# A change to a kernel

A Trainium2 kernel in raw Bass. Each change is traced through the code before it is run; then its result is given, and at the end why.

## The inputs

From the reference program:

~~~python
kernel_name = 'mk_cond_resid_d2_seqx_r4_9ea1a3'
_drawn_inputs = setup_inputs
def setup_inputs(seed: int=0):
    np.random.seed(seed)
    _w = jnp.asarray
    def _rec_inputs():
        import jax
        import jax.numpy as jnp
        _rk = jax.random.key(seed)
        x = -7.109e-05 + 0.9999 * jax.random.normal(jax.random.fold_in(_rk, 1), (8, 256, 1024), jnp.float32)
        _lenS = 256 - jax.random.randint(jax.random.fold_in(_rk, 7), (8,), 0, max(1, 256 // 4) + 1, jnp.int32)
        _lenS2 = 256 - jax.random.randint(jax.random.fold_in(_rk, 8), (8,), 0, max(1, 256 // 4) + 1, jnp.int32)
        itok_B_1_14 = jax.random.randint(jax.random.fold_in(_rk, 11), (8,), 1, 15, jnp.int32)
        itok_B_0_7 = jax.random.randint(jax.random.fold_in(_rk, 12), (8,), 0, 8, jnp.int32)
        return (x, itok_B_1_14, itok_B_0_7)
    x, itok_B_1_14, itok_B_0_7 = _rec_inputs()
    def _L0_cond_setup():
        import jax, jax.numpy as jnp
        import numpy as np
        B, S, D_IN = (8, 512, 1024)
        A, D_OUT = (16, 1024)
        key = jax.random.key(seed)
        k1, k2, k3 = jax.random.split(key, 3)
        x = jax.random.normal(k1, (B, S, D_IN), dtype=jnp.float32)
        weight = jax.random.normal(k2, (A, D_OUT, D_IN), dtype=jnp.float32) * 0.02
        adapter_ids = jax.random.randint(k3, (B,), 0, A, dtype=jnp.int64)
        return {'x': x, 'weight': weight, 'adapter_ids': adapter_ids}
    _L0_cond_all = _L0_cond_setup()
    _L0_cond_in = {k: v for k, v in _L0_cond_all.items() if k in ('weight',)}
    del _L0_cond_all
    def _L1_cond_setup():
        import jax, jax.numpy as jnp
        import numpy as np
        TOP_K = 2
        LANG_BIAS = 5.0
        SCALING = 32.0 / 16.0
        LANGUAGE_PAD_ID = -1
        key = jax.random.key(seed)
        ks = jax.random.split(key, 6)
        B, T, D, O, E, R = (4, 512, 1024, 1024, 8, 16)
        x = jax.random.normal(ks[0], (B, T, D), dtype=jnp.float32)
        language_ids = jax.random.randint(ks[1], (B,), 0, E).astype(jnp.int64)
        W = jax.random.normal(ks[2], (O, D), dtype=jnp.float32) * (1.0 / np.sqrt(D))
        Wr = jax.random.normal(ks[3], (E, D), dtype=jnp.float32) * (1.0 / np.sqrt(D))
        A = jax.random.normal(ks[4], (E, R, D), dtype=jnp.float32) * (1.0 / np.sqrt(D))
        Bm = jax.random.normal(ks[5], (O, R), dtype=jnp.float32) * 0.0
        Bm = jnp.broadcast_to(Bm, (E, O, R)) + jax.random.normal(ks[5], (E, O, R), dtype=jnp.float32) * 0.02
        return {'x': x, 'language_ids': language_ids, 'W': W, 'Wr': Wr, 'A': A, 'B': Bm}
    _L1_cond_all = _L1_cond_setup()
    _L1_cond_in = {k: v for k, v in _L1_cond_all.items() if k in ('W', 'Wr', 'A', 'B')}
    del _L1_cond_all
    return {'x': x, 'itok_B_1_14': itok_B_1_14, 'itok_B_0_7': itok_B_0_7, 'L0_cond_weight': _L0_cond_in['weight'], 'L1_cond_W': _L1_cond_in['W'], 'L1_cond_Wr': _L1_cond_in['Wr'], 'L1_cond_A': _L1_cond_in['A'], 'L1_cond_B': _L1_cond_in['B']}
def setup_inputs(seed=0):
    import zlib
    import numpy as np
    out = dict(_drawn_inputs(seed))
    spreads = {}
    factors = {'L1_cond_Wr': 2.95}
    for name, (base, spread) in spreads.items():
        noise = np.random.default_rng([zlib.crc32(name.encode()), seed]).standard_normal(out[name].shape)
        drawn = base * np.exp(spread * noise) if base else spread * noise
        out[name] = jnp.asarray(drawn.astype(out[name].dtype))
    for name, factor in factors.items():
        out[name] = (out[name] * factor).astype(out[name].dtype)
    return out
~~~

## The kernel

This version passes the check below.

~~~python
from contextlib import ExitStack
import concourse.bass as bass
from concourse import mybir
F32 = mybir.dt.float32
F32R = mybir.dt.float32r
BF16 = mybir.dt.bfloat16
I32 = mybir.dt.int32
U32 = mybir.dt.uint32
ALU = mybir.AluOpType
ACT = mybir.ActivationFunctionType
P = 128
NB = 8
TOK = 256
D = 1024
K = D // P
OT = D // P
NE = 8
R = 16
ER = NE * R
NT = TOK // P
LANG_BIAS = 5.0
OUT_N = [256, 384, 384]
ROW = D + ER + NE
TURN = OUT_N[0]
AR = ER + NE
H = ROW // 2
Q = H // 2
KC = K // 2
HK = KC * P
RING = 6
XP = 4
COLD = 8
WARM = 6
ASIS = 2
STEPS = 9
B11, B21, B22, T1, T2, T3, T4 = range(7)
B12 = T4
PLAIN = 1
A11, A12, A22 = range(3)
S2, S3, S1, S4 = range(4)
A21 = S4
CD, CX, CC, CB = 0, 2, 4, 6
PRODUCTS = ["P1", "P2", "P6", "P7", "P4", "P5", "P3"]
SNAPS = ["s1", "u2", "u3", "p5"]
def diagonal(k):
    at = (ROW - TURN + k * P) if k * P < TURN else (AR + k * P - TURN)
    if at + P <= H:
        return [(0, at, 0, P)]
    if at >= H:
        return [(1, at - H, 0, P)]
    return [(0, at, 0, H - at), (1, 0, H - at, P - H + at)]
def build(nc, xT, adapter_ids, lang_ids, w_adapt, w_res, b_lora, out):
    with ExitStack() as ctx:
        def sb(name, shape, dt=F32):
            return ctx.enter_context(nc.sbuf_tensor(name, shape, dt))
        def sb_two(name, shape, dt, other, other_shape, other_dt):
            at = (nc.sbuf_base + 31) // 32 * 32
            first = sb(name, shape, dt)
            return first, nc.alloc_sbuf_tensor_at(other, other_shape, other_dt, offset=at)
        def sem(name):
            return ctx.enter_context(nc.semaphore(name))
        w_at, w_hl, w_raw = [], [], []
        for i in range(7):
            w_at.append((nc.sbuf_base + 31) // 32 * 32)
            both = sb_two(f"w_hl{i}", [P, KC, 2, H], F32R, f"w_raw{i}", [P, KC, 2, H], F32)
            w_hl.append(both[0])
            w_raw.append(both[1])
        b_hl, b_raw = sb_two("b_hl", [P, 2, D], F32R, "b_raw", [P, 2, D], F32)
        a_hl, a_raw = sb_two("a_hl", [P, RING, 2, HK], F32R, "a_raw", [P, RING, 2, HK], F32)
        early_hl, early_raw = zip(*((nc.alloc_sbuf_tensor_at(f"early_hl{i}", [P, 4, 2, HK], F32R, offset=at),
                                     nc.alloc_sbuf_tensor_at(f"early_raw{i}", [P, 4, 2, HK], F32, offset=at))
                                    for i, at in enumerate(w_at[T1:T4])))
        x_hl, s_hl = sb_two("x_hl", [P, K, 2, TOK], F32R, "s_hl", [P, 4, 2, KC, P], F32R)
        x_raw = sb("x_raw", [P, K, TOK])
        y_hl = sb("y_hl", [P, 3, 2, KC, P], F32R)
        out_sb = sb("out_sb", [P, NT, ROW])
        ident = sb("ident", [P, P])
        iota8 = sb("iota8", [P, NE])
        lang_sb = sb("lang_sb", [P, NB], I32)
        bias = sb("bias", [P, NB * NE])
        logits = sb("logits", [P, NE])
        top = sb("top", [P, 8])
        top_at = sb("top_at", [P, 8], U32)
        spare = sb("spare", [P, 1])
        e2 = sb("e2", [P, 1])
        half = sb("half", [P, 1])
        p1 = sb("p1", [P, 1])
        p2 = sb("p2", [P, 1])
        g1 = sb("g1", [P, NE])
        g2 = sb("g2", [P, NE])
        gate = sb("gate", [P, NE])
        hgT_hl = sb("hgT_hl", [P, NT, 2, P], F32R)
        ps = ctx.enter_context(nc.psum_tensor("ps", [P, 8, 512], F32))
        lang_in = sem("lang_in")
        x_in = [sem(f"x_in{i}") for i in range(XP)]
        a_in = [sem(f"a_in{i}") for i in range(RING)]
        first_in = [sem(f"first_in{i}") for i in range(2)]
        early_in = [sem(f"early_in{i}") for i in range(2 * OT - RING)]
        w_in = [sem(f"w_in{k}") for k in range(K)]
        b_in = sem("b_in")
        zeros_set = sem("zeros_set")
        consts = sem("consts")
        bias_done = sem("bias_done")
        w_diag = sem("w_diag")
        w_high = sem("w_high")
        w_split = sem("w_split")
        b_high = sem("b_high")
        b_split = sem("b_split")
        t_sum = [sem(f"t_sum{i}") for i in range(4)]
        t_high = [sem(f"t_high{i}") for i in range(4)]
        t_split = [sem(f"t_split{i}") for i in range(4)]
        x_high = sem("x_high")
        x_split = sem("x_split")
        a_high = sem("a_high")
        a_split = sem("a_split")
        half_done = sem("half_done")
        y_part = sem("y_part")
        y_sum = sem("y_sum")
        y_high = sem("y_high")
        y_split = sem("y_split")
        a21_high = sem("a21_high")
        a21_split = sem("a21_split")
        b12_used = sem("b12_used")
        a21_used = sem("a21_used")
        h_done = sem("h_done")
        s_sum = sem("s_sum")
        s_high = sem("s_high")
        s_split = sem("s_split")
        product = sem("product")
        snap = sem("snap")
        hg_sum = sem("hg_sum")
        step = sem("step")
        exp_done = sem("exp_done")
        hg_done = sem("hg_done")
        hgT_done = sem("hgT_done")
        hgT_high = sem("hgT_high")
        hgT_split = sem("hgT_split")
        lora_done = sem("lora_done")
        evac_plain = sem("evac_plain")
        evac = sem("evac")
        stored = [sem(f"stored{t}") for t in range(NT)]
        def products_by(b, name, run):
            return (b - PLAIN) * 14 + PRODUCTS.index(name) * 2 + run + 1
        def snaps_by(b, name, run):
            return (b - PLAIN) * 8 + SNAPS.index(name) * 2 + run + 1
        def wait_evac(engine, b, piece):
            if 0 <= b < PLAIN:
                engine.wait_ge(evac_plain, b * 8 + piece + 1)
            elif b >= PLAIN:
                engine.wait_ge(evac, (b - PLAIN) * 8 + piece + 1)
        def banks(b):
            return [at + run for at in ((CC, CX, CB, CD) if b < PLAIN else (CD, CB, CC, CX)) for run in range(2)]
        def wait_bank(engine, b, bank):
            if b >= 0:
                wait_evac(engine, b, banks(b).index(bank))
        def stage1_bank(o):
            return (CD, CD + 1, CB, CB + 1)[o % 4]
        def h_bank(b, t):
            return banks(b)[4 * t]
        def result(b, piece):
            skip = AR if piece % 4 == 0 else 0
            return banks(b)[piece], slice(skip, Q), piece // 4, slice((piece % 4) * Q + skip, (piece % 4 + 1) * Q)
        def ring(b, m):
            return m if b == 0 else RING + (b - 1) * 2 * OT + m
        def half_row(b, m, tensors, early):
            if b == 0 and m >= RING:
                return early[(m - RING) // 4][:, (m - RING) % 4]
            return tensors[:, ring(b, m) % RING]
        def plain_operand(k, side):
            return ((B11, B12) if k < KC else (B21, B22))[side]
        def y_of(side, t):
            return x_raw[:, side * KC:(side + 1) * KC, t * P:(t + 1) * P]
        def diagonals(k):
            return sum(len(diagonal(j)) for j in range(k + 1))
        def splits(k):
            return k + 1 if k < KC else 2 * (k + 1) - KC
        def half_of(op, h):
            return 1 - h if op == T4 else h
        def load_first_x(engine, i):
            ks = slice(i * K // XP, (i + 1) * K // XP)
            engine.dma_start(x_raw[:, ks, :], xT[0, :, ks, :]).then_inc(x_in[i], 16)
        S_AT = {S1: (1, 1), S2: (0, 0), S3: (0, 1), S4: (1, 0)}
        block = ctx.enter_context(nc.Block())
        @block.sync
        def _(sp):
            def adapter(b):
                return sp.value_load(adapter_ids[0:1, bass.ds(b, 1)], min_val=0, max_val=w_adapt.shape[0] - 1)
            def load_x(b):
                if b == 1:
                    sp.wait_ge(a21_split, 1)
                    sp.wait_ge(b12_used, 1)
                else:
                    sp.wait_ge(s_split, (b - PLAIN) * 4)
                for i in range(XP):
                    ks = slice(i * K // XP, (i + 1) * K // XP)
                    sp.dma_start(x_raw[:, ks, :], xT[b, :, ks, :]).then_inc(x_in[i], 16)
            def load_a(b, a_id, m):
                g = ring(b, m)
                if b == 0 and m >= RING:
                    landed = early_in[m - RING]
                else:
                    landed = a_in[g % RING]
                    if g >= 2 * RING:
                        sp.wait_ge(half_done, g - 2 * RING + 2 * OT + 1)
                    elif g >= RING:
                        sp.wait_ge(half_done, g - RING + 1)
                at = slice(m % 2 * HK, (m % 2 + 1) * HK)
                sp.dma_start(half_row(b, m, a_raw, early_raw)[:, 1, :], w_adapt[a_id, m // 2, :, at]).then_inc(landed, 16)
            def load_half(to, k, side, landed):
                if side == 0:
                    sp.dma_start(to, w_res[k, :, TURN:TURN + H]).then_inc(landed, 16)
                else:
                    sp.dma_start(to[:, 0:ROW - TURN - H], w_res[k, :, TURN + H:ROW]).then_inc(landed, 16)
                    sp.dma_start(to[:, ROW - TURN - H:H], w_res[k, :, 0:TURN]).then_inc(landed, 16)
            def load_w(k):
                for side in range(2):
                    load_half(w_raw[plain_operand(k, side)][:, k % KC, 1, :], k, side, w_in[k])
            def load_b():
                sp.dma_start(b_raw[:, 1, 0:D - TURN], b_lora[:, TURN:D]).then_inc(b_in, 16)
                sp.dma_start(b_raw[:, 1, D - TURN:D], b_lora[:, 0:TURN]).then_inc(b_in, 16)
            def store(b, t, part):
                rows = slice(t * P, (t + 1) * P)
                if part == 0:
                    wait_evac(sp, b, 4 * t + 3)
                    sp.dma_start(out[b, rows, TURN:D], out_sb[:, t, AR:AR + D - TURN]).then_inc(stored[t], 16)
                else:
                    sp.dma_start(out[b, rows, 0:TURN], out_sb[:, t, ROW - TURN:ROW]).then_inc(stored[t], 16)
            a_id = adapter(0)
            for i in range(2):
                at = slice(i * HK // 2, (i + 1) * HK // 2)
                sp.dma_start(a_raw[:, 0, 1, at], w_adapt[a_id, 0, :, at]).then_inc(first_in[i], 16)
            for i in range(XP // 2, XP):
                load_first_x(sp, i)
            for m in range(1, 10):
                load_a(0, a_id, m)
            sp.dma_start(lang_sb[:], lang_ids).then_inc(lang_in, 16)
            for m in range(10, 2 * OT, 2):
                load_w((m - 10) // 2)
                load_a(0, a_id, m)
                load_a(0, a_id, m + 1)
            for k in range(3, K):
                load_w(k)
            a_id = adapter(1)
            load_b()
            for m in range(RING):
                load_a(1, a_id, m)
            load_x(1)
            a_next = adapter(2)
            for b in range(1, NB):
                for m in range(RING, 2 * OT):
                    load_a(b, a_id, m)
                    at = m - RING
                    if at in (0, 2, 4, 6):
                        store(b - 1, at // 4, at // 2 % 2)
                if b + 1 < NB:
                    a_id = a_next
                    for m in range(RING):
                        load_a(b + 1, a_id, m)
                    load_x(b + 1)
                    if b + 2 < NB:
                        a_next = adapter(b + 2)
            for t in range(NT):
                store(NB - 1, t, 0)
                store(NB - 1, t, 1)
            for t in range(NT):
                sp.wait_ge(stored[t], 32 * NB)
        @block.gpsimd
        def _(pool):
            iota_be = out_sb[:, 1, 0:NB * NE]
            nc.gpsimd.memset(ident[:], 0.0).then_inc(consts, 1)
            pool.wait_ge(consts, 1)
            nc.gpsimd.affine_select(out=ident[:], in_=ident[:], compare_op=ALU.not_equal, fill=1.0, base=0,
                                    pattern=[[-1, P]], channel_multiplier=1).then_inc(consts, 1)
            nc.gpsimd.iota(iota8[:], pattern=[[1, NE]], base=0, channel_multiplier=0,
                           allow_small_or_imprecise_dtypes=True).then_inc(consts, 1)
            nc.gpsimd.iota(iota_be, pattern=[[0, NB], [1, NE]], base=0, channel_multiplier=0,
                           allow_small_or_imprecise_dtypes=True).then_inc(consts, 1)
            pool.wait_ge(consts, 4)
            for k in range(K):
                pool.wait_ge(w_in[k], 48)
                for side, at, first, n in diagonal(k):
                    to = w_raw[plain_operand(k, side)][:, k % KC, 1, at:at + n]
                    nc.gpsimd.tensor_tensor(to, to, ident[:, first:first + n], ALU.add).then_inc(w_diag, 1)
        @block.scalar
        def _(act):
            def high_x(b, i):
                act.wait_ge(x_in[i], 16 * b + 16)
                if b == 1:
                    act.wait_ge(half_done, b * 2 * OT)
                    if i == A21:
                        act.wait_ge(a21_used, 1)
                elif b > 0:
                    act.wait_ge(product, products_by(b - 1, {S2: "P6", S3: "P7", S1: "P5", S4: "P3"}[i], 1))
                ks = slice(i * K // XP, (i + 1) * K // XP)
                nc.scalar.copy(x_hl[:, ks, 0, :], x_raw[:, ks, :]).then_inc(x_high, 1)
            def high_a(b, m):
                if b == 0 and m >= RING:
                    act.wait_ge(early_in[m - RING], 16)
                else:
                    g = ring(b, m)
                    act.wait_ge(a_in[g % RING], 16 * (g // RING + (0 if g % RING == 0 else 1)))
                nc.scalar.copy(half_row(b, m, a_hl, early_hl)[:, 0, :],
                               half_row(b, m, a_raw, early_raw)[:, 1, :]).then_inc(a_high, 1)
            def high_y(b, o):
                act.wait_ge(y_sum, b * OT + o + 1)
                if o < KC:
                    nc.scalar.copy(y_hl[:, A11, 0, o, :], x_raw[:, o, 0:P]).then_inc(y_high, 1)
                else:
                    nc.scalar.copy(y_hl[:, A12:A22 + 1, 0, o - KC, :],
                                   x_raw[:, o, :].rearrange("p (t n) -> p t n", t=NT)).then_inc(y_high, 1)
            def high_w(k):
                act.wait_ge(w_in[k], 48)
                act.wait_ge(w_diag, diagonals(k))
                for op in ((B11,) if k < KC else (B21, B22)):
                    nc.scalar.copy(w_hl[op][:, k % KC, 0, :], w_raw[op][:, k % KC, 1, :]).then_inc(w_high, 1)
            def high_b():
                act.wait_ge(b_in, 32)
                nc.scalar.copy(b_hl[:, 0, :], b_raw[:, 1, :]).then_inc(b_high, 1)
            def high_t(op, k):
                act.wait_ge(t_sum[op - T1], k + 1)
                if op == T4:
                    act.wait_ge(b12_used, 1)
                    act.wait_ge(t_sum[T1 - T1], k + 1)
                    act.wait_ge(t_sum[T3 - T1], k + 1)
                nc.scalar.copy(w_hl[op][:, k, half_of(op, 0), :],
                               w_raw[op][:, k, half_of(op, 1), :]).then_inc(t_high[op - T1], 1)
            def high_a21(b):
                act.wait_ge(half_done, (b + 1) * 2 * OT)
                act.wait_ge(y_sum, (b + 1) * OT)
                nc.scalar.copy(s_hl[:, A21, 0], y_of(0, 1)).then_inc(a21_high, 1)
            def high_s(b, s):
                act.wait_ge(s_sum, (b - PLAIN) * 4 + {S1: 1, S3: 2, S2: 3, S4: 4}[s])
                nc.scalar.copy(s_hl[:, s, 0], y_of(*S_AT[s])).then_inc(s_high, 1)
            def snapshot(b, name, run):
                after, bank, t, col = {"s1": ("P1", CX, 0, 0), "u2": ("P6", CX, 0, H),
                                       "u3": ("P7", CX, 1, 0), "p5": ("P5", CB, 1, H)}[name]
                act.wait_ge(product, products_by(b, after, run))
                act.wait_ge(stored[t], 32 * b)
                col += run * Q
                nc.scalar.copy(out_sb[:, t, col:col + Q], ps[:, bank + run, 0:Q]).then_inc(snap, 1)
            def weight_of_second(b, t):
                act.wait_ge(step, STEPS * (b * NT + t) + 2)
                nc.scalar.activation(e2[:], top[:, 0:1], ACT.Exp, bias=top[:, 1:2],
                                     scale=-1.0).then_inc(exp_done, 1)
            def high_hgT(b, t):
                act.wait_ge(hgT_done, b * NT + t + 1)
                nc.scalar.copy(hgT_hl[:, t, 0, :], ps[:, h_bank(b, t), Q:Q + P]).then_inc(hgT_high, 1)
            def plain_result(b, piece):
                bank, cols, t, to = result(b, piece)
                if b > 0:
                    act.wait_ge(stored[t], 32 * b)
                act.wait_ge(lora_done, b * 8 + piece + 1)
                nc.scalar.copy(out_sb[:, t, to], ps[:, bank, cols]).then_inc(evac_plain, 1)
            def stage1(b):
                for o in range(OT):
                    if b == 0:
                        for m in (2 * o + RING + 2, 2 * o + RING + 3):
                            if m < 2 * OT:
                                high_a(b, m)
                        high_y(b, o)
                        if o >= 2:
                            high_w(o - 2)
                        continue
                    m = 2 * o + 4
                    if RING <= m < 2 * OT:
                        high_a(b, m)
                    high_y(b, o)
                    if RING <= m < 2 * OT:
                        high_a(b, m + 1)
                    if b == PLAIN:
                        high_t(T3 if o < KC else T2, o % KC)
                        if o >= KC:
                            high_t(T4, o - KC)
            def stage2_first():
                high_a21(0)
                for k in range(OT - 2, K):
                    high_w(k)
                high_b()
                for i in range(XP - 1):
                    high_x(1, i)
                for m in range(RING):
                    high_a(1, m)
                high_x(1, XP - 1)
                weight_of_second(0, 0)
                high_hgT(0, 0)
                weight_of_second(0, 1)
                for piece in range(2):
                    plain_result(0, piece)
                high_hgT(0, 1)
                for piece in range(2, 8):
                    plain_result(0, piece)
            def stage2(b):
                more = b + 1 < NB
                snapshot(b, "s1", 0)
                snapshot(b, "s1", 1)
                for s in (S2, S3, S1, S4):
                    high_s(b, s)
                if b == PLAIN:
                    for k in range(KC):
                        high_t(T1, k)
                snapshot(b, "u2", 0)
                weight_of_second(b, 0)
                snapshot(b, "u2", 1)
                if more:
                    high_a(b + 1, 0)
                    high_a(b + 1, 1)
                snapshot(b, "u3", 0)
                if more:
                    high_a(b + 1, 2)
                    high_a(b + 1, 3)
                snapshot(b, "u3", 1)
                high_hgT(b, 0)
                if more:
                    high_x(b + 1, S2)
                    high_x(b + 1, S3)
                weight_of_second(b, 1)
                if more:
                    high_a(b + 1, 4)
                    high_a(b + 1, 5)
                snapshot(b, "p5", 0)
                snapshot(b, "p5", 1)
                if more:
                    high_x(b + 1, S1)
                high_hgT(b, 1)
                if more:
                    high_x(b + 1, S4)
            for i in range(XP // 2):
                load_first_x(act, i)
            for i in range(XP):
                high_x(0, i)
            for m in range(ASIS, RING + 2):
                high_a(0, m)
            for b in range(NB):
                stage1(b)
                if b == 0:
                    stage2_first()
                else:
                    stage2(b)
        @block.vector
        def _(dve):
            def low(to, raw, high):
                return nc.vector.tensor_tensor(to, raw, high.bitcast(F32), ALU.subtract)
            def low_x(b, i):
                ks = slice(i * K // XP, (i + 1) * K // XP)
                dve.wait_ge(x_high, b * XP + i + 1)
                low(x_hl[:, ks, 1, :], x_raw[:, ks, :], x_hl[:, ks, 0, :]).then_inc(x_split, 1)
            def low_a(b, m):
                dve.wait_ge(a_high, b * 2 * OT + m + 1 - ASIS)
                hl = half_row(b, m, a_hl, early_hl)
                low(hl[:, 1, :], half_row(b, m, a_raw, early_raw)[:, 1, :], hl[:, 0, :]).then_inc(a_split, 1)
            def sum_y(b, o):
                dve.wait_ge(half_done, b * 2 * OT + 2 * o + 2)
                if b == 0 and o == 0:
                    dve.wait_ge(x_split, XP)
                y = x_raw[:, o, :]
                if b <= PLAIN:
                    nc.vector.tensor_tensor(y, ps[:, stage1_bank(o), 0:TOK], y, ALU.add).then_inc(y_sum, 1)
                else:
                    nc.vector.tensor_tensor(y, ps[:, stage1_bank(o), 0:TOK], y, ALU.add).then_inc(y_part, 1)
                    dve.wait_ge(y_part, (b - PLAIN - 1) * OT + o + 1)
                    nc.vector.tensor_tensor(y, ps[:, stage1_bank(o), TOK:2 * TOK], y, ALU.add).then_inc(y_sum, 1)
            def low_y(b, o):
                dve.wait_ge(y_high, b * OT + o + 1)
                if o < KC:
                    low(y_hl[:, A11, 1, o, :], x_raw[:, o, 0:P], y_hl[:, A11, 0, o, :]).then_inc(y_split, 1)
                else:
                    low(y_hl[:, A12:A22 + 1, 1, o - KC, :], x_raw[:, o, :].rearrange("p (t n) -> p t n", t=NT),
                        y_hl[:, A12:A22 + 1, 0, o - KC, :]).then_inc(y_split, 1)
            def low_w(k):
                for op in ((B11,) if k < KC else (B21, B22)):
                    dve.wait_ge(w_high, splits(k) - (op == B21))
                    if op == B11:
                        dve.wait_ge(t_sum[T1 - T1], k + 1)
                    elif op == B21:
                        dve.wait_ge(t_sum[T4 - T1], k - KC + 1)
                    else:
                        dve.wait_ge(t_sum[T2 - T1], k - KC + 1)
                        dve.wait_ge(t_sum[T3 - T1], k - KC + 1)
                    low(w_hl[op][:, k % KC, 1, :], w_raw[op][:, k % KC, 1, :],
                        w_hl[op][:, k % KC, 0, :]).then_inc(w_split, 1)
            def sum_t1(k):
                dve.wait_ge(half_done, RING + min(k + 2, 4))
                dve.wait_ge(w_diag, diagonals(k))
                nc.vector.tensor_tensor(w_raw[T1][:, k, 1, :], w_raw[B12][:, k, 1, :], w_raw[B11][:, k, 1, :],
                                        ALU.subtract).then_inc(t_sum[T1 - T1], 1)
            def sums_t(k):
                dve.wait_ge(half_done, 2 * OT)
                dve.wait_ge(w_diag, diagonals(k + KC))
                b12, b21, b22, t1, t2, t3 = (w_raw[op][:, k, 1, :] for op in (B12, B21, B22, T1, T2, T3))
                nc.vector.tensor_tensor(t3, b22, b12, ALU.subtract).then_inc(t_sum[T3 - T1], 1)
                dve.wait_ge(t_sum[T1 - T1], k + 1)
                nc.vector.tensor_tensor(t2, b22, t1, ALU.subtract).then_inc(t_sum[T2 - T1], 1)
                dve.wait_ge(t_sum[T2 - T1], k + 1)
                nc.vector.tensor_tensor(w_raw[T4][:, k, half_of(T4, 1), :], b21, t2,
                                        ALU.subtract).then_inc(t_sum[T4 - T1], 1)
            def low_b():
                dve.wait_ge(b_high, 1)
                low(b_hl[:, 1, :], b_raw[:, 1, :], b_hl[:, 0, :]).then_inc(b_split, 1)
            def low_t(op, k):
                dve.wait_ge(t_high[op - T1], k + 1)
                if op == T1:
                    dve.wait_ge(t_sum[T2 - T1], k + 1)
                if op == T2:
                    dve.wait_ge(t_sum[T4 - T1], k + 1)
                low(w_hl[op][:, k, half_of(op, 1), :], w_raw[op][:, k, half_of(op, 1), :],
                    w_hl[op][:, k, half_of(op, 0), :]).then_inc(t_split[op - T1], 1)
            def low_a21(b):
                dve.wait_ge(a21_high, b + 1)
                low(s_hl[:, A21, 1], y_of(0, 1), s_hl[:, A21, 0]).then_inc(a21_split, 1)
            def sums_of_y(b):
                a11, a12, a21, a22 = y_of(0, 0), y_of(1, 0), y_of(0, 1), y_of(1, 1)
                n = (b - PLAIN) * 4
                dve.wait_ge(y_split, (b + 1) * OT)
                nc.vector.tensor_tensor(a22, a21, a22, ALU.add).then_inc(s_sum, 1)
                dve.wait_ge(s_sum, n + 1)
                nc.vector.tensor_tensor(a21, a11, a21, ALU.subtract).then_inc(s_sum, 1)
                dve.wait_ge(s_sum, n + 2)
                nc.vector.tensor_tensor(a11, a22, a11, ALU.subtract).then_inc(s_sum, 1)
                dve.wait_ge(s_sum, n + 3)
                nc.vector.tensor_tensor(a12, a12, a11, ALU.subtract).then_inc(s_sum, 1)
            def low_s(b, s):
                dve.wait_ge(s_high, (b - PLAIN) * 4 + s + 1)
                low(s_hl[:, s, 1], y_of(*S_AT[s]), s_hl[:, s, 0]).then_inc(s_split, 1)
            def gates(b, t):
                base = STEPS * (b * NT + t)
                bank = h_bank(b, t)
                if b < PLAIN:
                    dve.wait_ge(h_done, t + 1)
                    h = ps[:, bank, 0:AR]
                else:
                    name, before = (("s1", "P2"), ("u3", "P4"))[t]
                    dve.wait_ge(snap, snaps_by(b, name, 0))
                    dve.wait_ge(product, products_by(b, before, 0))
                    h = out_sb[:, t, 0:AR]
                    nc.vector.tensor_tensor(h, ps[:, bank, 0:AR], h, ALU.add).then_inc(hg_sum, 1)
                    dve.wait_ge(hg_sum, (b - PLAIN) * NT + t + 1)
                nc.vector.tensor_tensor(logits[:], h[:, ER:AR], bias[:, b * NE:(b + 1) * NE],
                                        ALU.add).then_inc(step, 1)
                dve.wait_ge(step, base + 1)
                nc.vector.memset(spare[:], 0.0)
                nc.vector.max(top[:], logits[:]).then_inc(step, 1)
                dve.wait_ge(step, base + 2)
                nc.vector.memset(spare[:], 0.0)
                nc.vector.max_index(top_at[:], top[:], logits[:]).then_inc(step, 1)
                dve.wait_ge(exp_done, b * NT + t + 1)
                nc.vector.tensor_scalar(half[:], e2[:], 1.0, 0.5, ALU.add, ALU.mult).then_inc(step, 1)
                dve.wait_ge(step, base + 4)
                nc.vector.reciprocal(p1[:], half[:]).then_inc(step, 1)
                dve.wait_ge(step, base + 5)
                nc.vector.tensor_tensor(p2[:], p1[:], e2[:], ALU.mult).then_inc(step, 1)
                nc.vector.scalar_tensor_tensor(out=g1[:], in0=iota8[:], scalar=top_at[:, 0:1],
                                               in1=p1[:].to_broadcast([P, NE]), op0=ALU.is_equal,
                                               op1=ALU.mult).then_inc(step, 1)
                dve.wait_ge(step, base + 6)
                nc.vector.scalar_tensor_tensor(out=g2[:], in0=iota8[:], scalar=top_at[:, 1:2],
                                               in1=p2[:].to_broadcast([P, NE]), op0=ALU.is_equal,
                                               op1=ALU.mult).then_inc(step, 1)
                dve.wait_ge(step, base + 8)
                nc.vector.tensor_tensor(gate[:], g1[:], g2[:], ALU.add).then_inc(step, 1)
                dve.wait_ge(step, base + 9)
                nc.vector.tensor_tensor(out_sb[:, t, 0:ER].rearrange("p (e r) -> p e r", e=NE),
                                        h[:, 0:ER].rearrange("p (e r) -> p e r", e=NE),
                                        gate[:].rearrange("p (e r) -> p e r", r=1).to_broadcast([P, NE, R]),
                                        ALU.mult).then_inc(hg_done, 1)
            def low_hgT(b, t):
                dve.wait_ge(hgT_high, b * NT + t + 1)
                low(hgT_hl[:, t, 1, :], ps[:, h_bank(b, t), Q:Q + P], hgT_hl[:, t, 0, :]).then_inc(hgT_split, 1)
            def finish(b, piece):
                bank, cols, t, to = result(b, piece)
                dve.wait_ge(lora_done, b * 8 + piece + 1)
                nc.vector.tensor_tensor(out_sb[:, t, to], ps[:, bank, cols], out_sb[:, t, to],
                                        ALU.add).then_inc(evac, 1)
            def language_bias():
                dve.wait_ge(consts, 4)
                dve.wait_ge(lang_in, 16)
                nc.vector.tensor_tensor(bias[:].rearrange("p (b e) -> p b e", b=NB),
                                        out_sb[:, 1, 0:NB * NE].rearrange("p (b e) -> p b e", b=NB),
                                        lang_sb[:].rearrange("p (b e) -> p b e", e=1).to_broadcast([P, NB, NE]),
                                        ALU.is_equal).then_inc(bias_done, 1)
                dve.wait_ge(bias_done, 1)
                nc.vector.tensor_scalar(bias[:], bias[:], LANG_BIAS, None, ALU.mult).then_inc(bias_done, 1)
                dve.wait_ge(bias_done, 2)
            def stage1(b):
                for o in range(OT):
                    if b == 0:
                        for m in (2 * o + RING + 2, 2 * o + RING + 3):
                            if m < 2 * OT:
                                low_a(b, m)
                    sum_y(b, o)
                    if b > 0:
                        for m in (2 * o + 4, 2 * o + 5):
                            if RING <= m < 2 * OT:
                                low_a(b, m)
                    low_y(b, o)
                    if b == 0 and o == 2:
                        language_bias()
                    if b == 0 and o >= KC - 1 and o < 2 * KC - 1:
                        sum_t1(o - KC + 1)
                        low_w(o - KC + 1)
                    if b == PLAIN:
                        low_t(T3 if o < KC else T2, o % KC)
            def stage2_first():
                sums_t(0)
                low_w(KC)
                low_a21(0)
                for k in range(1, KC):
                    sums_t(k)
                    low_w(k + KC)
                low_b()
                for i in range(XP - 1):
                    low_x(1, i)
                gates(0, 0)
                low_a(1, 0)
                low_a(1, 1)
                low_hgT(0, 0)
                gates(0, 1)
                low_x(1, XP - 1)
                low_a(1, 2)
                low_hgT(0, 1)
                for m in range(3, RING):
                    low_a(1, m)
            def stage2(b):
                more = b + 1 < NB
                sums_of_y(b)
                for s in (S2, S3, S1, S4):
                    low_s(b, s)
                if b == PLAIN:
                    for k in range(KC):
                        low_t(T4, k)
                gates(b, 0)
                if b == PLAIN:
                    for k in range(KC):
                        low_t(T1, k)
                if more:
                    for m in range(4):
                        low_a(b + 1, m)
                low_hgT(b, 0)
                if more:
                    low_x(b + 1, S2)
                    low_x(b + 1, S3)
                gates(b, 1)
                if more:
                    low_a(b + 1, 4)
                    low_a(b + 1, 5)
                    low_x(b + 1, S1)
                low_hgT(b, 1)
                finish(b, 0)
                if more:
                    low_x(b + 1, S4)
                for piece in range(1, 8):
                    finish(b, piece)
            nc.vector.memset(out_sb[:, 0, 0:TOK], 0.0).then_inc(zeros_set, 1)
            for i in range(XP):
                low_x(0, i)
            for m in range(ASIS, RING + 2):
                low_a(0, m)
            for b in range(NB):
                stage1(b)
                if b == 0:
                    stage2_first()
                else:
                    stage2(b)
        @block.tensor
        def _(pe):
            def stage1(b):
                for o in range(OT):
                    bank = ps[:, stage1_bank(o), :]
                    if o >= 4:
                        pe.wait_ge(y_sum, b * OT + o - 3)
                    else:
                        wait_bank(pe, b - 1, stage1_bank(o))
                    for k in range(K):
                        m = 2 * o + k // KC
                        if b == 0 and o == 0:
                            if k < KC and k % 2 == 0:
                                pe.wait_ge(first_in[k // 2], 16)
                            elif k == KC:
                                pe.wait_ge(a_in[1], 16)
                            if k % (K // XP) == 0:
                                pe.wait_ge(x_in[k // (K // XP)], 16)
                            last = nc.tensor.matmul(bank[:, 0:TOK], a_raw[:, m, 1, k % KC * P:(k % KC + 1) * P],
                                                    x_raw[:, k, :], start=(k == 0), stop=(k == K - 1))
                            if k % KC == KC - 1:
                                last.then_inc(half_done, 1)
                            continue
                        if k % KC == 0:
                            pe.wait_ge(a_split, b * 2 * OT + m + 1 - ASIS)
                        if o == (1 if b == 0 else 0) and k % (K // XP) == 0:
                            pe.wait_ge(x_split, b * XP + k // (K // XP) + 1)
                        ko = slice(k % KC * P, (k % KC + 1) * P)
                        hl = half_row(b, m, a_hl, early_hl)
                        a_h, a_l = hl[:, 0, ko], hl[:, 1, ko]
                        if b <= PLAIN:
                            nc.tensor.matmul(bank[:, 0:TOK], a_h, x_hl[:, k, 0, :], start=(k == 0), stop=False)
                            nc.tensor.matmul(bank[:, 0:TOK], a_h, x_hl[:, k, 1, :], start=False, stop=False)
                        else:
                            nc.tensor.matmul(bank, a_h, x_hl[:, k, :, :].rearrange("p h n -> p (h n)"),
                                             start=(k == 0), stop=False)
                        last = nc.tensor.matmul(bank[:, 0:TOK], a_l, x_hl[:, k, 0, :], start=False, stop=(k == K - 1))
                        if k % KC == KC - 1:
                            last.then_inc(half_done, 1)
            def plain(k, y, into, sides, start, stop):
                for i, (yy, h) in enumerate(((y[:, 0, k % KC, :], 0), (y[:, 0, k % KC, :], 1), (y[:, 1, k % KC, :], 0))):
                    for bank, side in zip(into, sides):
                        op = plain_operand(k, side)
                        for run in range(2):
                            last = nc.tensor.matmul(ps[:, bank + run, 0:Q], yy,
                                                    w_hl[op][:, k % KC, h, run * Q:(run + 1) * Q],
                                                    start=(start and i == 0), stop=(stop and i == 2))
                return last
            def turn(b, t):
                pe.wait_ge(hg_done, b * NT + t + 1)
                nc.tensor.matmul(ps[:, h_bank(b, t), Q:Q + P], out_sb[:, t, 0:ER], ident[:], start=False, stop=True,
                                 is_transpose=True, skip_group_check=True).then_inc(hgT_done, 1)
            def lora(b, t):
                pe.wait_ge(hgT_split, b * NT + t + 1)
                if b == 0:
                    pe.wait_ge(b_split, 1)
                for piece in range(4 * t, 4 * t + 4):
                    if b >= PLAIN and piece in (6, 7):
                        pe.wait_ge(snap, snaps_by(b, "u3", piece - 6))
                    bank, cols, _, to = result(b, piece)
                    at = slice(to.start - AR, to.stop - AR)
                    for i, (g, h) in enumerate(((0, 0), (0, 1), (1, 0))):
                        last = nc.tensor.matmul(ps[:, bank, cols], hgT_hl[:, t, g, :], b_hl[:, h, at],
                                                start=False, stop=(i == 2), skip_group_check=True)
                    last.then_inc(lora_done, 1)
            def stage2_first():
                pe.wait_ge(y_sum, OT - 2)
                for k in range(KC):
                    pe.wait_ge(y_split, k + 1)
                    pe.wait_ge(w_split, splits(k))
                    plain(k, y_hl[:, A11], (CC,), (0,), k == 0, False)
                    for t, bank in ((0, CX), (1, CD)):
                        for run in range(2):
                            last = nc.tensor.matmul(ps[:, bank + run, 0:Q], x_raw[:, k, t * P:(t + 1) * P],
                                                    w_raw[B12][:, k, 1, run * Q:(run + 1) * Q],
                                                    start=(k == 0), stop=False)
                last.then_inc(b12_used, 1)
                pe.wait_ge(a21_split, 1)
                pe.wait_ge(y_sum, OT)
                for k in range(KC):
                    last = plain(k, s_hl[:, A21], (CB,), (0,), k == 0, False)
                last.then_inc(a21_used, 1)
                for k in range(KC, K):
                    pe.wait_ge(y_split, k + 1)
                    pe.wait_ge(w_split, splits(k))
                    last = plain(k, y_hl[:, A12], (CC, CX), (0, 1), False, k == K - 1)
                last.then_inc(h_done, 1)
                for k in range(KC, K):
                    last = plain(k, y_hl[:, A22], (CB,), (0,), False, k == K - 1)
                last.then_inc(h_done, 1)
                for k in range(KC, K):
                    plain(k, y_hl[:, A22], (CD,), (1,), False, k == K - 1)
                    if k == KC:
                        turn(0, 0)
                    elif k == K - 2:
                        lora(0, 0)
                        turn(0, 1)
                lora(0, 1)
            def multiply(y, op, bank, run, start):
                for k in range(KC):
                    for i, (yl, h) in enumerate(((0, 0), (0, 1), (1, 0))):
                        last = nc.tensor.matmul(ps[:, bank + run, 0:Q], y[:, yl, k, :],
                                                w_hl[op][:, k, half_of(op, h), run * Q:(run + 1) * Q],
                                                start=(start and k == 0 and i == 0), stop=(k == KC - 1 and i == 2),
                                                skip_group_check=True)
                last.then_inc(product, 1)
            def stage2(b):
                n = (b - PLAIN) * 4
                pe.wait_ge(y_split, b * OT + KC)
                for run in range(2):
                    wait_bank(pe, b - 1, CX + run)
                    multiply(y_hl[:, A11], B11, CX, run, True)
                pe.wait_ge(y_split, (b + 1) * OT)
                for run in range(2):
                    multiply(y_hl[:, A12], B21, CD, run, True)
                pe.wait_ge(s_split, n + 1)
                if b == PLAIN:
                    pe.wait_ge(t_split[T2 - T1], KC)
                for run in range(2):
                    pe.wait_ge(snap, snaps_by(b, "s1", run))
                    multiply(s_hl[:, S2], T2, CX, run, False)
                pe.wait_ge(s_split, n + 2)
                if b == PLAIN:
                    pe.wait_ge(t_split[T3 - T1], KC)
                for run in range(2):
                    pe.wait_ge(snap, snaps_by(b, "u2", run))
                    multiply(s_hl[:, S3], T3, CX, run, False)
                turn(b, 0)
                if b == PLAIN:
                    pe.wait_ge(t_split[T4 - T1], KC)
                for run in range(2):
                    wait_bank(pe, b - 1, CC + run)
                    multiply(y_hl[:, A22], T4, CC, run, True)
                pe.wait_ge(s_split, n + 3)
                if b == PLAIN:
                    pe.wait_ge(t_split[T1 - T1], KC)
                for run in range(2):
                    wait_bank(pe, b - 1, CB + run)
                    multiply(s_hl[:, S1], T1, CB, run, True)
                pe.wait_ge(s_split, n + 4)
                for run in range(2):
                    pe.wait_ge(snap, snaps_by(b, "p5", run))
                    multiply(s_hl[:, S4], B22, CB, run, False)
                    if run == 0:
                        turn(b, 1)
                lora(b, 0)
                lora(b, 1)
            pe.wait_ge(zeros_set, 1)
            zeros = out_sb[:, 0, 0:TOK].bitcast(BF16)
            for _ in range(COLD + WARM):
                nc.tensor.matmul(ps[:, CX, :], zeros[:, 0:P], zeros, start=True, stop=True)
            for b in range(NB):
                stage1(b)
                if b == 0:
                    stage2_first()
                else:
                    stage2(b)
def kernel(x, itok_B_1_14, itok_B_0_7, L0_cond_weight, L1_cond_W, L1_cond_Wr, L1_cond_A, L1_cond_B):
    import numpy as np
    import concourse.bacc as bacc
    from concourse.bass_utils import run_bass_kernel_spmd
    x, weight, W, Wr, A, B = (np.asarray(a) for a in (x, L0_cond_weight, L1_cond_W, L1_cond_Wr, L1_cond_A, L1_cond_B))
    n_adapters = weight.shape[0]
    xT = x.transpose(0, 2, 1).reshape(NB, K, P, TOK).transpose(0, 2, 1, 3)
    w_adapt = weight.reshape(n_adapters, OT, P, K, P).transpose(0, 1, 4, 3, 2).reshape(n_adapters, OT, P, K * P)
    WT = W.T
    cut = OUT_N[0]
    w_res = np.concatenate([WT[:, :cut], A.reshape(ER, D).T, Wr.T, WT[:, cut:]], axis=1).reshape(K, P, ROW)
    b_lora = B.transpose(0, 2, 1).reshape(ER, D)
    arrays = {
        "xT": xT,
        "adapter_ids": np.asarray(itok_B_1_14).reshape(1, NB),
        "lang_ids": np.broadcast_to(np.asarray(itok_B_0_7), (P, NB)),
        "w_adapt": w_adapt,
        "w_res": w_res,
        "b_lora": b_lora,
    }
    arrays = {name: np.ascontiguousarray(a) for name, a in arrays.items()}
    nc = bacc.Bacc("TRN2", target_bir_lowering=False, num_devices=1)
    aps = [nc.dram_tensor(name, a.shape, mybir.dt.from_np(a.dtype), kind="ExternalInput").ap()
           for name, a in arrays.items()]
    out = nc.dram_tensor("out", (NB, TOK, D), F32, kind="ExternalOutput").ap()
    build(nc, *aps, out)
    got = run_bass_kernel_spmd(nc, [arrays], core_ids=[0])
    return got.results[0]["out"]
~~~

## The check

Each version is built for the chip and then run in the instruction-level simulator with its race detector on. The run must end, and the outputs must be finite and agree with the reference within bounds. A version can fail by a data race, a semaphore race, a deadlock, NaN or inf, wrong values, a read of memory that it has not written, or a refusal by the build. The simulator fills memory that was never written with NaN and refuses most reads of bytes that still belong to an earlier tile. The race detector takes semaphore waits and drains, with what follows from them, as order. Queue order serves between TensorE's matmuls and transposes, except in the row-tile case below; on another engine it does not order a compute instruction's write after an earlier compute instruction's read, whatever the distance. It also counts as data races, when nothing orders them, two engines on one PSUM bank and 32-partition quadrant, reads included; two matmuls from different row tiles of one tiling mode into one bank and quadrant; and two Pool instructions in which different Q7 cores both read or both write the same 16 partitions, the cores being counted from each operand's start partition. A wait on an engine's compute instruction covers its earlier compute instructions. Most reads of SBUF or PSUM bytes last written under another tensor's name are refused, padding included.

## Change 1, to the kernel above

~~~diff
--- before.py
+++ after.py
@@ -31,7 +31,7 @@
 XP = 4
 COLD = 8
 WARM = 6
-ASIS = 2
+ASIS = 4
 STEPS = 9
 B11, B21, B22, T1, T2, T3, T4 = range(7)
 B12 = T4
@@ -452,6 +452,7 @@
                 dve.wait_ge(half_done, b * 2 * OT + 2 * o + 2)
                 if b == 0 and o == 0:
                     dve.wait_ge(x_split, XP)
+                    dve.wait_ge(half_done, ASIS)
                 y = x_raw[:, o, :]
                 if b <= PLAIN:
                     nc.vector.tensor_tensor(y, ps[:, stage1_bank(o), 0:TOK], y, ALU.add).then_inc(y_sum, 1)
@@ -671,12 +672,12 @@
                         wait_bank(pe, b - 1, stage1_bank(o))
                     for k in range(K):
                         m = 2 * o + k // KC
-                        if b == 0 and o == 0:
-                            if k < KC and k % 2 == 0:
+                        if b == 0 and m < ASIS:
+                            if m == 0 and k % 2 == 0:
                                 pe.wait_ge(first_in[k // 2], 16)
-                            elif k == KC:
-                                pe.wait_ge(a_in[1], 16)
-                            if k % (K // XP) == 0:
+                            elif m > 0 and k % KC == 0:
+                                pe.wait_ge(a_in[m], 16)
+                            if o == 0 and k % (K // XP) == 0:
                                 pe.wait_ge(x_in[k // (K // XP)], 16)
                             last = nc.tensor.matmul(bank[:, 0:TOK], a_raw[:, m, 1, k % KC * P:(k % KC + 1) * P],
                                                     x_raw[:, k, :], start=(k == 0), stop=(k == K - 1))
@@ -685,7 +686,7 @@
                             continue
                         if k % KC == 0:
                             pe.wait_ge(a_split, b * 2 * OT + m + 1 - ASIS)
-                        if o == (1 if b == 0 else 0) and k % (K // XP) == 0:
+                        if o == (ASIS // 2 if b == 0 else 0) and k % (K // XP) == 0:
                             pe.wait_ge(x_split, b * XP + k // (K // XP) + 1)
                         ko = slice(k % KC * P, (k % KC + 1) * P)
                         hl = half_row(b, m, a_hl, early_hl)
~~~

### Trace

1. The hunks in order:
   - `ASIS` goes from 2 to 4. It sets the start of `range(ASIS, RING + 2)` on ACT and DVE, and the offsets in the waits on `a_high` and `a_split`.
   - `sum_y` gains `dve.wait_ge(half_done, ASIS)` for b 0, o 0, before the write of `x_raw[:, 0, :]`.
   - In PE `stage1`, the plain fp32 branch now covers `m < ASIS`, that is o 0 and 1. It touches `a_raw` slots 0 to 3, `x_raw`, PSUM banks 0 and 1, `first_in`, `a_in[1..3]` and `x_in`.
   - The `x_split` wait for batch 0 moves from o 1 to o `ASIS // 2` = 2.

2. Do the `a_high` and `a_split` counts still agree? In batch 0 ACT runs `high_a(0, 4..7)` up front. Then `stage1` adds m = 8,9 at o 0, 10,11 at o 1, 12,13 at o 2 and 14,15 at o 3. That makes 12 increments in the order of m. `low_a(0,4)` waits for 0+4+1-4 = 1, `low_a(0,9)` for 6 and `low_a(0,15)` for 12. `low_a(1,0)` waits for 16+0+1-4 = 13, the thirteenth increment. `low_a(7,15)` waits for 112+12 = 124 = 128-4, the last one. DVE issues `low_a` in the same order of m, so PE's `a_split` wait has the same values: m 4 waits for 1 and b 1, m 0 waits for 13. The counts agree.

3. The plain branch, by hand. With o 0:
   - k 0: m 0, `first_in[0]` and `x_in[0]`.
   - k 2: `first_in[1]` and `x_in[1]`.
   - k 4: m 1, `a_in[1]` and `x_in[2]`.
   - k 6: `x_in[3]`, and m is 1, so `k % KC == 0` is false and no `a_in` wait is needed.

   With o 1, k 0 has m 2 and waits `a_in[2]`, and k 4 has m 3 and waits `a_in[3]`. `x_raw` was fully waited for in o 0 on the same engine. SP's `for m in range(1, 10): load_a(0, a_id, m)` issues m 2 and 3 with g < RING and no `half_done` wait, into `a_raw[:, m, 1, :]` with `landed = a_in[m]`. PE reads the same bytes under the same name, `a_raw`. Each wait names the DMA that wrote the bytes.

4. Are the operands legal and the accumulation whole? `a_raw[:, 2, 1, 0:128]` is [128,128] F32 and `x_raw[:, k, :]` is [128,256] F32, of the same shapes and types as in o 0. The output is `ps[:, stage1_bank(1), 0:256]`, 1 KiB in bank 1. `start=(k == 0)` opens the group and `stop` falls at k 7. Since ASIS is even, all eight k of o 1 take the plain branch, so no group mixes types halfway and none lacks its start. The PSUM page of the Trainium skill says the first matmul's flag clears the bank's bits in the quadrants it writes. Bank 1 holds no other open group at this point. The warm-up matmuls go to CX = 2. This closes.

5. Can ACT or DVE still write `a_raw` slots 2 and 3 during batch 0, under PE's raw read? The low half is written over the raw half, `low(hl[:, 1, :], ...)`, so a leftover `low_a(0,2)` would corrupt it. The first loop now starts at 4 on both engines, and the `stage1` loops start at 8. Nobody writes these slots before batch 1.

6. Reuse of slots 2 and 3: `load_a(1, 2)` has g = 8 and waits `half_done >= 8 - 6 + 1 = 3`. `load_a(1, 3)` waits for 4. `last.then_inc(half_done, 1)` sits in the plain branch at k 3 and k 7. Thus m 2 gives value 3 and m 3 gives value 4, each attached to the last matmul that reads that slot. The TensorE page says matmuls complete in program order. The DMA is therefore ordered after the raw reads. ACT's `high_a(1, 2)` waits `a_in[2] >= 16*(1+1) = 32`, after both DMAs.

   Could the increments of two DMAs on `a_in[2]` meet PE's wait for 16? The second is issued only after `half_done` 3, which follows PE's wait, so that wait is met by the first alone. ACT's first wait on this semaphore is 32, which is the full total of the two. `a_in[3]` is the same with `half_done` 4.

   `a_hl[:, 2, 0, :]` is first written by ACT in batch 1 and read by PE after `a_split` 15. It was never written in batch 0 and is not read there either.

7. The new danger is `x_raw`. `sum_y(0, 0)` overwrites `x_raw[:, 0, :]`, and PE's o 1 now reads `x_raw[:, 0..7, :]` directly. The old wait `half_done >= 2` covers only o 0. The added `dve.wait_ge(half_done, ASIS)` waits for 4, reached at m 3, k 7, the last plain matmul. `sum_y(0, 1)` and later ones come after it on DVE. PE's o 2 has m 4 and 5, takes the split branch and reads `x_hl`. The readers on the other engines are covered by `dve.wait_ge(x_split, XP)`, which also implies `x_high` 4. The overwrite is closed.

8. Can that wait close a cycle? Reaching `half_done` 4 needs `zeros_set`, from DVE's first instruction, and `first_in`, `x_in` and `a_in[1..3]`, these last all DMAs without waits on compute. `wait_bank(pe, -1, ...)` does nothing, and the `y_sum` wait begins at o 4, asking for 1. PE at o 2 needs `a_split` 1 and 2 and `x_split` 1 to 4, all issued by DVE before `sum_y(0,0)`. At o 3, m 6 and 7 need `a_split` 3 and 4, also up front. PE at o 4 waits for `y_sum` 1, which needs `half_done` 4, already given. Before `sum_y(0,0)` DVE runs `low_a(0, 8)` and `low_a(0, 9)`, which need `a_high` 5 and 6. ACT issues those two `high_a` before `high_y(0, 0)`. No cycle.

9. The moved `x_split` wait: PE's first read of `x_hl` is now o 2, k 0. There `o == ASIS // 2` is true, and k 0, 2, 4, 6 wait for `x_split` 1 to 4. For b ≥ 1 the value remains o 0 and the counts `b * XP + ...` are unchanged. Every read of `x_hl` is covered.

10. Did anything else lean on the removed splits? `sum_t1(0)` writes over early rows after `half_done >= 8`, which covers m 6 and 7. PE still gets those through `a_split`, so ACT's and DVE's reads of them precede it. `high_a21(0)` and `high_x(1, i)` wait for `half_done` 16, unchanged. PSUM bank 0, read by `sum_y(0,0)`, is next written at o 4 behind `y_sum` 1. Bank 1 is read after `half_done` 4 and rewritten at o 5 behind `y_sum` 2. No bank overlap arises.

11. Values: o 1 uses a whole fp32 product instead of three products of split parts, with the same contraction over eight k. The result for this output block is at least as close. Space is unchanged, since no allocation depends on `ASIS`.

12. No fault was found. The riskiest new access is PE's read of `x_raw` in o 1 against DVE's in-place `sum_y(0, 0)`, and `dve.wait_ge(half_done, ASIS)` closes it. Next is the refill of ring slots 2 and 3, closed by `sp.wait_ge(half_done, g - RING + 1)`. The forecast is that the version passes.

Verdict before the run: it passes the check (chance of passing: 96 in 100).

### Result

The version passed the check. It also gave the right result on a Trainium2 chip.

## Why change 1 passed

A near version failed with a data race:

~~~text
RaceCondition: Single-core race (core 0)
WRITE(x_raw) without proper synchronization with prior op READ(x_raw) which is PE instruction #23, but this WRITE is only synchronized with PE instructions through #22.
Prior Instruction I-3388 :  PE Matmult wait:S[a_in2]>=16 out=[dt.float32@ps_set+512:[[4096, 128], [1, 256]]] in=[dt.float32@x_raw_set:[[2048, 128], [1, 256]], dt.float32@a_raw_57_set+2560:[[6144, 128], [1, 128]]] start_tensor_calc=True stop_tensor_calc=False tile_size=(128, 128) tile_position=(0, 0) 
[cut]
~~~

From that version to this one:

~~~diff
--- before.py
+++ after.py
@@ -453,4 +453,5 @@
                 if b == 0 and o == 0:
                     dve.wait_ge(x_split, XP)
+                    dve.wait_ge(half_done, ASIS)
                 y = x_raw[:, o, :]
                 if b <= PLAIN:
~~~

With `ASIS = 4`, PE multiplies `a_raw` by `x_raw[:, k, :]` directly in o 1 as well as o 0. The easiest thing to break is the in-place `sum_y(0, 0)`, which writes `x_raw[:, 0, :]`. Its older wait is `half_done >= 2`, which covers only o 0, and `x_split` counts DVE's own reads.

The added `dve.wait_ge(half_done, ASIS)` waits for 4, the increment on m 3, k 7, the last raw matmul.

The near version differs only by that line. Its message names PE #23: `wait:S[a_in2]>=16`, output at `ps_set+512` (bank 1), input `x_raw_set` at offset 0, weights at `a_raw_57_set+2560`, which is 2·1024 + 512, so slot 2. `COLD + WARM` gives 14 matmuls and o 0 gives 8, so #22 ends o 0 and #23 is the first of o 1. The write was ordered only through #22. The printed part of the message gives no id for the write, but it must be `sum_y(0, 0)`: the read starts at `x_raw` offset 0, that call is the first to overwrite those bytes, its `half_done >= 2` is the order through #22, and the removed line stands in it.

The rule, from the stated check and the message: a wait on a PE compute instruction covers that one and earlier compute instructions, not later reads. The SBUF bytes could likewise be overwritten early on a chip, since by the skill's overview the engines synchronize only through semaphores; the near version was not run there.

When ASIS was 2, `half_done >= 2` already covered every raw read.

The trace in hindsight. The forecast was right. Step 7 decided it: it found that `half_done >= 2` covers only o 0 and that the new wait for 4 reaches m 3, k 7. The near run confirms the first half, that `half_done >= 2` stops at the end of o 0; the pass bears out that the wait for 4 suffices. Recounted: 12 `a_high` increments in batch 0, 124 for `low_a(7, 15)`, refill waits of 3 and 4, and 32 on `a_in[2]` all agree. Step 11's claim that the fp32 product is at least as close was a judgement; the pass shows only that it stays within bounds. The pass also settles for the checker that step 8's added wait closes no cycle.

To carry over. When a change makes more matmuls read a raw buffer that another engine later overwrites in place, check that the overwriter waits for the last of the new reads, because the old count may stop at the earlier ones.
